# Rotary retention, channel mixing, masked cross-attention and gated feed-forward, 64 sequences

A Trainium2 kernel in raw Bass, and a series of changes to it. Each change is traced through the code, then its result is given.

The kernel takes 64 sequences two at a time and software-pipelines them: one body call runs stages A and B for group u, the masked attention C for group j one behind, and the gated feed-forward D for group i one further behind. PE, ACT, DVE, Pool and the DMA queue each run their own instruction stream, and every order between them comes from a counting semaphore. The chains AB and CD each own two PSUM ring banks whose items alternate over the banks in the order of AB_ITEMS or CD_ITEMS. For an item of index k in its bank, PE's claim waits for the k earlier drains of that iteration, and a reader waits for k + 1 fills. SBUF buffers such as t1, t2 and qk are reused by several stages, guarded by the signals in S and by the rings' fills and drains.

## The inputs

The reference program's inputs, by name, type and shape:

~~~text
x: float32 [64, 128, 256]
ctx_1024: float32 [64, 128, 256]
mask_Bx1x1xS2_if1: int32 [64, 1, 1, 128]
L0_xattn_W_Q: float32 [16, 256, 16]
L0_xattn_W_K: float32 [16, 256, 16]
L0_xattn_W_V: float32 [16, 256, 16]
L0_xattn_g_w: float32 [256, 256]
L0_xattn_g_b: float32 [256]
L0_xattn_out_w: float32 [256, 256]
L0_xattn_out_b: float32 [256]
L0_ffn_W_r: float32 [256, 256]
L0_ffn_W_k: float32 [256, 256]
L0_ffn_W_v: float32 [256, 256]
L0_ffn_mu_r: float32 [256]
L0_ffn_mu_k: float32 [256]
L1_xattn_Wq: float32 [256, 256]
L1_xattn_bq: float32 [256]
L1_xattn_Wk: float32 [256, 256]
L1_xattn_bk: float32 [256]
L1_xattn_Wv: float32 [256, 256]
L1_xattn_bv: float32 [256]
L1_xattn_Wo: float32 [256, 256]
L1_xattn_bo: float32 [256]
L1_ffn_w_gate: int32 [768, 256]
L1_ffn_w_up: int32 [768, 256]
L1_ffn_w_down: int32 [256, 768]
~~~

## The kernel

This version passes the check below. Parts that the changes do not touch are left out, as marked.

~~~python
from contextlib import ExitStack
import concourse.bass as bass
from concourse import mybir
P = 128
SEQ = 64
GS = 2
NG = SEQ // GS
D = 256
NC = D // P
H = 16
HD = D // H
HP = 2 * HD
PAIRS = H // 2
QUADS = H // 4
HID = 768
NHC = HID // P
EPS = 1e-5
NEWTON = 3
NEG = -1e9
F32 = mybir.dt.float32
F32R = mybir.dt.float32r
BF16 = mybir.dt.bfloat16
I32 = mybir.dt.int32
ALU = mybir.AluOpType
ACT = mybir.ActivationFunctionType
AX_X = mybir.AxisListType.X
AB_ITEMS = (["x_T", "ctx_T", "q", "q_rot", "k", "k_rot", "v"] + [f"score{p}" for p in range(PAIRS - 1)]
            + ["gate", f"score{PAIRS - 1}", "c_k", "o_T0", "o_T1", "y_T", "out", "x1_T", "recept", "key", "c_v", "mix"])
CD_ITEMS = (["x_T", "q"] + [f"rough{p}" for p in range(PAIRS)] + ["max_T"]
            + [f"score{p}" for p in range(PAIRS)] + ["o_T0", "o_T1", "y_T", "out", "x3_T"]
            + [f"hidden{i}" for i in range(NHC)])
if len(AB_ITEMS) % 2 or len(CD_ITEMS) % 2:
    raise ValueError("each ring bank has the same number of items in every iteration")
class Signal:
    def __init__(self, sem, per):
        self.sem, self.per = sem, per
    def wait(self, eng, it, count=None):
        eng.wait_ge(self.sem, it * self.per + (self.per if count is None else count))
    def wait_prev(self, eng, it, count=None):
        if isinstance(it, int) and it == 0:
            return
        eng.wait_ge(self.sem, (it - 1) * self.per + (self.per if count is None else count))
class Ring:
    def __init__(self, banks, filled, drained, items):
# ... lines 45 to 47 left out
    def bank(self, name):
        return self.banks[self.where[name][0]]
    def claim(self, pe, it, name):
        b, k = self.where[name]
        if isinstance(it, int) and it * self.per + k == 0:
            return self.banks[b]
        pe.wait_ge(self.drained[b], it * self.per + k)
        return self.banks[b]
    def wait(self, eng, it, name):
        b, k = self.where[name]
        eng.wait_ge(self.filled[b], it * self.per + k + 1)
        return self.banks[b]
    def done(self, eng, it, name):
        b, k = self.where[name]
        eng.wait_ge(self.drained[b], it * self.per + k + 1)
    def fill(self, ins, name):
        ins.then_inc(self.filled[self.where[name][0]], 1)
    def drain(self, ins, name):
        ins.then_inc(self.drained[self.where[name][0]], 1)
def build(nc, io):
    ctx = ExitStack()
    with ctx:
        def sb(name, shape, dt=F32):
            return ctx.enter_context(nc.sbuf_tensor(name, shape, dt))
        def psum(name, shape, dt=F32):
            return ctx.enter_context(nc.psum_tensor(name, shape, dt))
        def sem(name):
            return ctx.enter_context(nc.semaphore(name))
        names = ["a_q", "a_q_rot", "a_k", "a_k_rot", "a_v", "a_gate", "a_out",
                 "b_r", "b_k", "b_v", "c_q", "c_k", "c_v", "c_out"]
        W = {n: (sb(f"{n}_hi", [P, NC, D], F32R), sb(f"{n}_lo", [P, NC, D], F32R)) for n in names}
# ... lines 79 to 96 left out
        COL = {"mu_r": 0, "mu_k": 2, "bq": 4, "bk": 6, "even": 8, "odd": 9}
# ... lines 98 to 107 left out
                self.rstd = sb(f"{n}_rstd", [P, GS])
        class Chain:
            def __init__(self, n):
                self.x_hi = sb(f"{n}_x_hi", [P, NC, GS * P], F32R)
                self.x_lo = sb(f"{n}_x_lo", [P, NC, GS * P], F32R)
                self.t1 = sb(f"{n}_t1", [P, 2 * D])
                self.t2 = sb(f"{n}_t2", [P, 2 * D])
                self.qk = sb(f"{n}_qk", [P, 2, 2 * D])
                self.qv_hi = sb(f"{n}_qv_hi", [P, NC, GS, 2, P], F32R)
                self.qv_lo = sb(f"{n}_qv_lo", [P, NC, GS, 2, P], F32R)
                self.k_hi = sb(f"{n}_k_hi", [P, NC, GS * P], F32R)
                self.k_lo = sb(f"{n}_k_lo", [P, NC, GS * P], F32R)
                self.o_sb = [self.qk[:, 0, :], self.qk[:, 1, :] if n == "ab" else self.t2[:]]
                self.v = sb(f"{n}_v", [P, GS, H, HP])
                self.p = sb(f"{n}_p", [P, 2, GS, 2, P])
                self.y = sb(f"{n}_y", [P, 2, NC, GS * P], F32R)
                self.xb = sb(f"{n}_xb", [P, GS, D])
                self.norm = Norm(n)
                self.ring = [psum(f"{n}_ring{i}", [P, 512]) for i in range(2)]
                self.o = psum(f"{n}_o", [P, QUADS, GS, P])
        AB, CD = Chain("ab"), Chain("cd")
        A0 = Norm("a0")
        sg = sb("sg", [P, GS, D])
        x2 = sb("x2", [P, GS, D])
        xs = sb("xs", [P, NC, GS, P + 1])
# ... lines 133 to 146 left out
        def signals(**per):
            return {n: Signal(sem(n), k) for n, k in per.items()}
        S = signals(
# ... lines 150 to 166 left out
        NLOAD, NDVE_CONST, NACT_CONST = 15, 10, 3
        def flat(x):
            n = len(x.shape)
            names_ = "abcdef"[:n - 1]
            return x[:].rearrange("p " + " ".join(names_) + " -> p (" + " ".join(names_) + ")")
        def raw(x):
            return x.bitcast(F32)
        stepped = sem("stepped")
        def apart(eng):
            eng.sem_inc(stepped, 1)
        stage = [AB.qk[:].rearrange("p a n -> p (a n)"), CD.qk[:].rearrange("p a n -> p (a n)")]
        wf = [flat(AB.v), flat(CD.p)]
        SCALES = {"a_out": 0.5, "b_v": 0.5, "c_q": 0.25}
# ... lines 180 to 187 left out
        def width(part):
            return part[3].shape[1] * part[3].shape[2]
        block = ctx.enter_context(nc.Block())
        def seqs(u):
            return slice(GS * u, GS * u + GS) if isinstance(u, int) else bass.ds(GS * u, GS)
        @block.sync
        def _(sp):
# ... lines 195 to 224 left out
            def store(j):
                S["d_x4"].wait(sp, j)
                sp.dma_start(io["out"][seqs(j)].rearrange("s p c -> p s c"), xo).then_inc(S["out_done"].sem, 16)
            loads(0)
# ... lines 229 to 240 left out
        def _(pe):
# ... lines 242 to 256 left out
            def token_major(bank, n, x_hi, x_lo, chunks=NC):
# ... lines 258 to 267 left out
                return ins
            def transposes(bank, src):
                ins = None
                for c in range(NC):
# ... lines 272 to 274 left out
                return ins
            def scores(ch, bank, p, add_max):
                c, g = p // 4, p % 4
                r = slice(32 * g, 32 * g + 32)
# ... lines 279 to 290 left out
                return ins
            def attend(ch, p):
                ins = None
                for s in range(GS):
                    for par in range(2):
                        h = 2 * p + par
                        j, quad = h % 4, h // 4
                        ins = pe.matmul(ch.o[32 * j:32 * j + 32, quad, s, :], ch.v[:, s, h, :],
                                        ch.p[:, p % 2, s, par, :], start=True, stop=True, skip_group_check=True,
                                        tile_position=(0, 32 * j))
                return ins
            def heads_to_tokens(ch, bank, s):
                ins = None
                for quad in range(QUADS):
                    src = ch.o_sb[quad // 2][:, (quad % 2 * GS + s) * P:(quad % 2 * GS + s + 1) * P]
                    ins = pe.transpose(bank[:, quad * P:(quad + 1) * P], src, ident[:])
                return ins
            def ctx_T(u):
                bank = r_ab.claim(pe, u, "ctx_T")
                S["ctx_in"].wait(pe, u)
                r_ab.fill(transposes(bank, cin[:].rearrange("p s c -> p (s c)")), "ctx_T")
            def x_T(u):
                bank = r_ab.claim(pe, u, "x_T")
                S["a_xhat"].wait(pe, u)
                r_ab.fill(transposes(bank, sg[:].rearrange("p s c -> p (s c)")), "x_T")
            def a_v(u):
                bank = r_ab.claim(pe, u, "v")
                r_ab.done(pe, u, "ctx_T")
                r_ab.fill(token_major(bank, "a_v", c_hi, c_lo), "v")
            def a_gate(u):
                bank = r_ab.claim(pe, u, "gate")
                r_ab.fill(token_major(bank, "a_gate", AB.x_hi, AB.x_lo), "gate")
            def a_proj(u, item, n, hi, lo):
                if item == "q":
                    r_ab.done(pe, u, "x_T")
                r_ab.fill(channel_major(r_ab, u, item, n, hi, lo), item)
# ... lines 327 to 334 left out
            def a_attend(u, p):
                r_ab.done(pe, u, f"score{p}")
                if p == 0:
                    r_ab.done(pe, u, "v")
                    S["a_osb"].wait_prev(pe, u, 1)
                if p == PAIRS // 2:
                    S["a_osb"].wait_prev(pe, u, 2)
                attend(AB, p).then_inc(S["a_pv"].sem, 1)
            def a_o_T(u, s):
                bank = r_ab.claim(pe, u, f"o_T{s}")
                S["a_osb"].wait(pe, u)
                r_ab.fill(heads_to_tokens(AB, bank, s), f"o_T{s}")
            def a_y_T(u):
                bank = r_ab.claim(pe, u, "y_T")
                S["a_yg"].wait(pe, u)
                r_ab.fill(transposes(bank, AB.t2[:]), "y_T")
            def a_out(u):
                bank = r_ab.claim(pe, u, "out")
                r_ab.done(pe, u, "y_T")
                r_ab.fill(token_major(bank, "a_out", AB.y[:, 0], AB.y[:, 1]), "out")
            def x1_T(u):
                bank = r_ab.claim(pe, u, "x1_T")
                S["b_xhat"].wait(pe, u)
# ... lines 358 to 367 left out
            def b_mix(u):
# ... lines 369 to 371 left out
                r_ab.fill(token_major(bank, "b_v", AB.y[:, 0], AB.y[:, 1]), "mix")
            def c_k(u):
                r_ab.fill(channel_major(r_ab, u, "c_k", "c_k", c_hi, c_lo), "c_k")
            def c_v(u):
                bank = r_ab.claim(pe, u, "c_v")
                r_ab.fill(token_major(bank, "c_v", c_hi, c_lo), "c_v")
            def c_x_T(j):
                bank = r_cd.claim(pe, j, "x_T")
                S["c_xhat"].wait(pe, j)
                r_cd.fill(transposes(bank, CD.qk[:, 0, :]), "x_T")
            def c_q(j):
                r_cd.done(pe, j, "x_T")
                r_cd.fill(channel_major(r_cd, j, "q", "c_q", CD.x_hi, CD.x_lo), "q")
            def c_rough(j, p):
                bank = r_cd.claim(pe, j, f"rough{p}")
                if p == 0:
                    S["c_q_hi"].wait(pe, j)
                    S["c_kv"].wait(pe, j)
                    S["c_mask"].wait(pe, j)
                c, g = p // 4, p % 4
                r = slice(32 * g, 32 * g + 32)
                ins = None
                for s in range(GS):
                    dst = bank[:, s * 256:(s + 1) * 256]
                    kv = CD.y[r, :, :, :].rearrange("p v c (s k) -> p v c s k", s=GS)[:, :, c, s, :]
                    pe.matmul(dst, q_hi[r, c, s * P:(s + 1) * P], kv, start=True, stop=False)
                    ins = pe.matmul(dst, sel[:, PAIRS, :], mask_add[:, s * P:(s + 1) * P].rearrange("r (o k) -> r o k", o=1)
                                    .broadcast_to([P, 2, P]), start=False, stop=True)
                r_cd.fill(ins, f"rough{p}")
            def c_max_T(j):
                bank = r_cd.claim(pe, j, "max_T")
                S["c_part1"].wait(pe, j)
                bf = bank[:].bitcast(BF16)
                for s in range(GS):
                    for par in range(2):
                        o = (s * 2 + par) * P
                        ins = pe.transpose(bf[:, o:o + P],
                                           mx_parts[:, s, par, :, :].rearrange("q a b -> q (a b)"), ident_bf[:])
                r_cd.fill(ins, "max_T")
            def c_score(j, p):
                bank = r_cd.claim(pe, j, f"score{p}")
                if p == 0:
                    S["c_qv_hi"].wait(pe, j)
                    S["c_qv_lo"].wait(pe, j)
                    S["c_k_hi"].wait(pe, j)
                    S["c_k_lo"].wait(pe, j)
                    r_cd.done(pe, j, "max_T")
                r_cd.fill(scores(CD, bank, p, True), f"score{p}")
            def c_attend(j, p):
                r_cd.done(pe, j, f"score{p}")
                if p == 0:
                    r_ab.done(pe, j, "c_v")
                    S["d_x4"].wait_prev(pe, j)
                if p == PAIRS // 2:
                    S["c_osb"].wait_prev(pe, j, 2)
                attend(CD, p).then_inc(S["c_pv"].sem, 1)
            def c_o_T(j, s):
                bank = r_cd.claim(pe, j, f"o_T{s}")
                S["c_osb"].wait(pe, j)
                r_cd.fill(heads_to_tokens(CD, bank, s), f"o_T{s}")
            def c_y_T(j):
                bank = r_cd.claim(pe, j, "y_T")
                r_cd.done(pe, j, "o_T0")
                r_cd.done(pe, j, "o_T1")
                r_cd.fill(transposes(bank, CD.t1[:]), "y_T")
# ... lines 437 to 440 left out
            def x3_T(j):
                bank = r_cd.claim(pe, j, "x3_T")
                S["d_xhat"].wait(pe, j)
                r_cd.fill(transposes(bank, CD.t1[:]), "x3_T")
            def d_hidden(j, i):
                item = f"hidden{i}"
                bank = r_cd.claim(pe, j, item)
                if i == 0:
                    r_cd.done(pe, j, "x3_T")
                channel_major(r_cd, j, item, "d_gate", CD.x_hi, CD.x_lo, 1, i * P, bank[:, 0:256])
                r_cd.fill(channel_major(r_cd, j, item, "d_up", CD.x_hi, CD.x_lo, 1, i * P, bank[:, 256:512]), item)
            def d_down(j, i):
                S["d_h_hi"].wait(pe, j, i + 1)
                S["d_h_lo"].wait(pe, j, i + 1)
                acc = CD.o[:, 0:2, :, :].rearrange("p a b c -> p (a b c)")
                w_hi, w_lo = W["d_down"][0][:, i, :], W["d_down"][1][:, i, :]
                for s in range(GS):
                    h_hi = CD.qv_hi[:, i % 2, 0, :, :].rearrange("p a b -> p (a b)")[:, s * P:(s + 1) * P]
                    h_lo = CD.qv_lo[:, i % 2, 0, :, :].rearrange("p a b -> p (a b)")[:, s * P:(s + 1) * P]
                    for k, (h, w) in enumerate(((h_hi, w_hi), (h_lo, w_hi), (h_hi, w_lo))):
                        ins = pe.matmul(acc[:, s * D:(s + 1) * D], h, w,
                                        start=(i == 0 and s == 0 and k == 0), stop=(i == NHC - 1 and k == 2),
                                        skip_group_check=True)
                ins.then_inc(S["d_down"].sem, 1)
            def body(u, j, i):
                ab, c, d = u is not None, j is not None, i is not None
                if ab:
                    x_T(u)
                    ctx_T(u)
                    a_proj(u, "q", "a_q", AB.x_hi, AB.x_lo)
                    a_proj(u, "q_rot", "a_q_rot", AB.x_hi, AB.x_lo)
                    a_proj(u, "k", "a_k", c_hi, c_lo)
                    a_proj(u, "k_rot", "a_k_rot", c_hi, c_lo)
                    a_v(u)
                if d:
                    x3_T(i)
                    d_hidden(i, 0)
                    d_hidden(i, 1)
                    d_down(i, 0)
                    d_hidden(i, 2)
                    d_down(i, 1)
                for p in range(PAIRS + 1):
                    if ab and p < PAIRS:
                        a_score(u, p)
                    if d and p in (0, 2, 4):
                        d_hidden(i, p // 2 + 3)
                        d_down(i, p // 2 + 2)
                    if ab and p == PAIRS - 2:
                        a_gate(u)
                    if c and p == PAIRS - 1:
                        c_q(j)
                    if ab and p > 0:
                        a_attend(u, p - 1)
                    if c and p == 5:
                        c_x_T(j)
                if d:
                    d_down(i, NHC - 1)
                if ab:
                    c_k(u)
                    a_o_T(u, 0)
                    a_o_T(u, 1)
                for p in range(PAIRS):
                    if c:
                        c_rough(j, p)
                if c:
                    c_max_T(j)
                if ab:
                    a_y_T(u)
                for p in range(PAIRS + 1):
                    if c and p < PAIRS:
                        c_score(j, p)
                    if ab and p == 1:
                        a_out(u)
                    if c and p > 0:
                        c_attend(j, p - 1)
                    if ab and p == 4:
                        x1_T(u)
                    if ab and p == PAIRS - 1:
                        b_recept(u)
                if ab:
                    b_key(u)
                if c:
                    c_o_T(j, 0)
                    c_o_T(j, 1)
                if ab:
                    c_v(u)
                if c:
                    c_y_T(j)
                if ab:
                    b_mix(u)
                if c:
                    c_out(j)
            pe.wait_ge(load, 16 * NLOAD)
            pe.wait_ge(mask_prep, 4)
            pe.transpose(AB.ring[0][:, 0:SEQ], CD.t2[0:SEQ, 0:P], ident[0:SEQ, 0:SEQ])
            pe.transpose(AB.ring[0][:, SEQ:2 * SEQ], CD.t2[0:SEQ, P:2 * P], ident[0:SEQ, 0:SEQ]).then_inc(mask_T, 1)
            pe.wait_ge(w_lo_done, len(parts))
            pe.wait_ge(dve_const, NDVE_CONST)
# ... lines 539 to 547 left out
        def _(act):
            def ctx_hi(u):
                bank = r_ab.wait(act, u, "ctx_T")
                act.activation(flat(c_hi), bank[:], ACT.Copy).then_inc(S["a_c_hi"].sem, 1)
            def x_hi(ring, it, item, ch, sig):
                bank = ring.wait(act, it, item)
                act.activation(flat(ch.x_hi), bank[:], ACT.Copy).then_inc(S[sig].sem, 1)
            def values(u):
                bank = r_ab.wait(act, u, "v")
                r_ab.drain(act.activation(AB.v[:, :, :, 0:HD].rearrange("p s h e -> p (s h) e"),
                                          bank[:].rearrange("p (a e) -> p a e", e=HD), ACT.Copy), "v")
            def by_parity(dst, src, par):
                return act.activation(dst[:].rearrange("p c s a t -> p (c s) a t")[:, :, par, :],
                                      src.rearrange("p (a t) -> p a t", t=P), ACT.Copy,
                                      scale=cols[:, COL["even"] + par:COL["even"] + par + 1])
            def qv_high(ch, it, n):
                if n == "a":
                    S["a_qk"].wait(act, it, 1)
                else:
                    r_cd.done(act, it, "q")
                    S["d_down"].wait_prev(act, it)
                for par in range(2):
                    by_parity(ch.qv_hi, ch.qk[:, 0, :], par).then_inc(S[n + "_qv_hi"].sem, 1)
            def c_qv_lo(j):
                S["c_q_lo"].wait(act, j)
                for par in range(2):
                    by_parity(CD.qv_lo, CD.t2[:], par).then_inc(S["c_qv_lo"].sem, 1)
            def a_th(u):
                r_ab.done(act, u, "gate")
                act.activation(AB.t2[:], AB.t1[:], ACT.Tanh, scale=0.5).then_inc(S["a_th"].sem, 1)
            def a_k_hi(u):
                S["a_qk"].wait(act, u, 2)
                act.activation(flat(AB.k_hi), AB.qk[:, 1, :], ACT.Copy).then_inc(S["a_k_hi"].sem, 1)
            def osb(ch, n, it, half_):
                S[n + "_pv"].wait(act, it, 4 * half_ + 4)
                act.activation(ch.o_sb[half_], ch.o[:, 2 * half_:2 * half_ + 2, :, :].rearrange("p a b c -> p (a b c)"),
                               ACT.Copy).then_inc(S[n + "_osb"].sem, 1)
            def a_sq(u, s):
                bank = r_ab.wait(act, u, f"o_T{s}")
                S["a_sg"].wait(act, u)
                act.activation(AB.t1[:, s * D:(s + 1) * D].rearrange("p (h e) -> p h e", e=HD),
                               bank[:].rearrange("p (h e) -> p h e", e=HP)[:, :, 0:HD],
                               ACT.Square).then_inc(S["a_sq"].sem, 1)
            def y_hi(ring, it, ch, n):
                bank = ring.wait(act, it, "y_T")
                act.activation(flat(ch.y[:, 0]), bank[:], ACT.Copy).then_inc(S[n + "_y_hi"].sem, 1)
            def b_xs(u):
                bank = r_ab.wait(act, u, "x1_T")
                r_ab.drain(act.activation(xs[:, :, :, 1:P + 1].rearrange("p c s t -> p (c s) t"),
                                          bank[:].rearrange("p (a t) -> p a t", t=P), ACT.Copy), "x1_T")
            def b_xr_hi(u):
                S["b_xr"].wait(act, u)
                act.activation(flat(AB.x_hi), AB.t2[:], ACT.Copy).then_inc(S["b_xr_hi"].sem, 1)
            def b_xk_hi(u):
                S["b_xk"].wait(act, u)
                act.activation(flat(AB.k_hi), AB.qk[:, 0, :], ACT.Copy).then_inc(S["b_xk_hi"].sem, 1)
            def b_th(u):
                bank = r_ab.wait(act, u, "recept")
                S["b_xr_lo"].wait(act, u)
                r_ab.drain(act.activation(AB.t2[:], bank[:], ACT.Tanh, scale=0.5), "recept")
            def b_relu(u):
                bank = r_ab.wait(act, u, "key")
                act.activation(AB.qk[:, 1, :], bank[:], ACT.Relu).then_inc(S["b_relu"].sem, 1)
            def b_k2_hi(u):
                r_ab.done(act, u, "key")
                act.activation(flat(AB.y[:, 0]), AB.t1[:], ACT.Copy).then_inc(S["b_k2_hi"].sem, 1)
            def plus_bias(ring, j, item, slot, col):
                bank = ring.wait(act, j, item)
                for m in range(NC):
                    ins = act.activation(CD.qk[:, slot, m * 256:(m + 1) * 256], bank[:, m * 256:(m + 1) * 256],
                                         ACT.Identity, bias=col[:, m:m + 1])
                ring.drain(ins, item)
            def c_k_hi(j):
                r_ab.done(act, j, "c_k")
                act.activation(flat(CD.k_hi), CD.qk[:, 1, :], ACT.Copy).then_inc(S["c_k_hi"].sem, 1)
            def c_q_hi(j):
                bank = r_cd.wait(act, j, "q")
                for m in range(NC):
                    act.activation(q_hi[:, m, :], bank[:, m * 256:(m + 1) * 256], ACT.Identity,
                                   bias=bq4[:, m:m + 1]).then_inc(S["c_q_hi"].sem, 1)
            def c_mT(j):
                bank = r_cd.wait(act, j, "max_T")
                r_cd.drain(act.activation(flat(m_T), bank[:].bitcast(BF16)[:, 0:GS * 2 * P], ACT.Copy), "max_T")
            def c_exp(j, p):
                bank = r_cd.wait(act, j, f"score{p}")
                if p == 0:
                    S["c_kcols"].wait(act, j)
# ... lines 635 to 645 left out
            def d_h_hi(j, i):
                r_cd.done(act, j, f"hidden{i}")
                if i >= 2:
                    S["d_down"].wait(act, j, i - 1)
                act.activation(flat(CD.qv_hi[:, i % 2, 0]), CD.t2[:, (i % 2) * 256:(i % 2) * 256 + 256],
                               ACT.Copy).then_inc(S["d_h_hi"].sem, 1)
            def body(u, j, i):
# ... lines 653 to 672 left out
                for p in range(PAIRS):
                    if d and p in (0, 2, 4):
                        d_th(i, p // 2 + 3)
                        d_h_hi(i, p // 2 + 3)
                    if ab and p == 5:
                        osb(AB, "a", u, 0)
                if c:
                    x_hi(r_cd, j, "x_T", CD, "c_x_hi")
                if ab:
                    a_th(u)
                if c:
                    c_q_hi(j)
                if ab:
                    osb(AB, "a", u, 1)
                if c:
                    plus_bias(r_cd, j, "q", 0, bq4)
                if ab:
                    plus_bias(r_ab, u, "c_k", 1, cols[:, COL["bk"]:COL["bk"] + 2])
                if ab:
                    a_sq(u, 0)
                    a_sq(u, 1)
                if c:
                    qv_high(CD, j, "c")
                if c:
                    c_qv_lo(j)
                if ab:
                    y_hi(r_ab, u, AB, "a")
                if c:
                    c_mT(j)
                for p in range(PAIRS):
                    if c:
                        c_exp(j, p)
                    if ab and p == 4:
                        b_xs(u)
                    if c and p == 5:
                        osb(CD, "c", j, 0)
                    if ab and p == 6:
                        b_xr_hi(u)
                        b_xk_hi(u)
                if ab:
                    b_th(u)
                if c:
                    osb(CD, "c", j, 1)
                if ab:
                    b_relu(u)
                    b_k2_hi(u)
                if c:
                    y_hi(r_cd, j, CD, "c")
            act.wait_ge(load, 16 * NLOAD)
            for i, part in enumerate(parts):
                act.wait_ge(w_ready, i + 1)
                act.activation(part[1], wf[i % 2][:, 0:width(part)], ACT.Copy).then_inc(w_hi_done, 1)
            act.wait_ge(mask_T, 1)
            for i in range(2):
                act.activation(key_tab[:, :, i], AB.ring[0][:, i * SEQ:(i + 1) * SEQ], ACT.Copy).then_inc(act_const, 1)
            act.activation(bq4[:], cols[:, COL["bq"]:COL["bq"] + 2], ACT.Copy, scale=0.25).then_inc(act_const, 1)
            act.wait_ge(act_const, NACT_CONST)
            act.wait_ge(v_zero, 1)
            body(0, None, None)
# ... lines 732 to 738 left out
        def _(dve):
# ... lines 740 to 746 left out
            def low(ring, it, item, sig, lo, hi):
                bank = ring.wait(dve, it, item)
                S[sig].wait(dve, it)
                ring.drain(dve.tensor_tensor(lo, bank[:], raw(hi), ALU.subtract), item)
            def table(i):
                return rope[:, i:i + 1, :].broadcast_to([P, 2 * GS, P])
            def rows(x):
                return x.rearrange("p (a t) -> p a t", t=P)
            def a_gate(u):
                bank = r_ab.wait(dve, u, "gate")
                r_ab.drain(dve.tensor_tensor(AB.t1[:].rearrange("p (s n) -> p s n", s=GS), bank[:].rearrange("p (s n) -> p s n", s=GS),
                                             bias[:, 0:1, :].broadcast_to([P, GS, D]), ALU.add), "gate")
            def a_sg(u):
                S["a_th"].wait(dve, u)
                dve.scalar_tensor_tensor(flat(sg), AB.t2[:], 1.0, AB.t1[:], ALU.add, ALU.mult).then_inc(S["a_sg"].sem, 1)
            def a_rotate(u, i):
                item = ("q", "q_rot", "k", "k_rot")[i]
# ... lines 764 to 775 left out
            def c_values(u):
                bank = r_ab.wait(dve, u, "c_v")
                if not (isinstance(u, int) and u == 0):
                    r_cd.wait(dve, u - 1, "o_T1")
                r_ab.drain(dve.tensor_tensor(CD.v[:, :, :, 0:HD], bank[:].rearrange("p (s h e) -> p s h e", s=GS, e=HD),
                                             bias[:, 2:3, :].rearrange("p o (h e) -> p o h e", e=HD).broadcast_to([P, GS, H, HD]),
                                             ALU.add), "c_v")
            def k_low(ch, it, n):
                S[n + "_k_hi"].wait(dve, it)
                dve.tensor_tensor(flat(ch.k_lo), ch.qk[:, 1, :], raw(flat(ch.k_hi)), ALU.subtract).then_inc(S[n + "_k_lo"].sem, 1)
            def a_decay(u, p):
                bank = r_ab.wait(dve, u, f"score{p}")
                if p >= 2:
                    S["a_pv"].wait(dve, u, p - 1)
# ... lines 790 to 795 left out
            def a_ssq(u, s):
                S["a_sq"].wait(dve, u, s + 1)
                dve.tensor_reduce(ssq[:, s, :], AB.t1[:, s * D:(s + 1) * D].rearrange("p (h e) -> p h e", e=HD),
                                  AX_X, ALU.add).then_inc(S["a_ssq"].sem, 1)
            def a_y(u, s):
                bank = r_ab.wait(dve, u, f"o_T{s}")
                S["a_grstd"].wait(dve, u)
                r_ab.drain(dve.tensor_tensor(flat(AB.p[:, 0])[:, s * D:(s + 1) * D].rearrange("p (h e) -> p h e", e=HD), heads(bank),
                                             gn_rstd[:, s, :].rearrange("p (h o) -> p h o", o=1).broadcast_to([P, H, HD]), ALU.mult), f"o_T{s}")
            def residual(ring, it, ch, n):
                bank = ring.wait(dve, it, "out")
                S[n + "_xb"].wait(dve, it)
                ring.drain(dve.tensor_tensor(flat(ch.xb), bank[:], flat(ch.xb), ALU.add), "out")
# ... lines 809 to 844 left out
            def c_kv(j):
                r_ab.done(dve, j, "c_k")
                for par in range(2):
                    dve.tensor_scalar(flat(CD.y[:, par]), CD.qk[:, 1, :], cols[:, COL["even"] + par:COL["even"] + par + 1],
                                      None, ALU.mult).then_inc(S["c_kv"].sem, 1)
            def c_max(j, p):
                bank = r_cd.wait(dve, j, f"rough{p}")
                r_cd.drain(dve.tensor_reduce(mx[:, p, :, :].rearrange("q s a -> q (s a)"),
                                             bank[:].rearrange("q (a k) -> q a k", k=P), AX_X, ALU.max), f"rough{p}")
            def c_parts(j):
                r_cd.done(dve, j, f"rough{PAIRS - 2}")
                r_cd.done(dve, j, f"rough{PAIRS - 1}")
                parts_ = mx_parts[:].rearrange("q s a g r -> q (s a) g r")
                for c in range(NC):
                    m = mx[:, 4 * c:4 * c + 4, :, :].rearrange("q g s a -> q (s a) g")
                    dve.tensor_copy(parts_[:, :, :, c], m).then_inc(S["c_part0"].sem, 1)
                for c in range(NC):
                    m = mx[:, 4 * c:4 * c + 4, :, :].rearrange("q g s a -> q (s a) g")
                    S["c_part0"].wait(dve, j, c + 1)
                    dve.tensor_tensor(parts_[:, :, :, NC + c], m, parts_[:, :, :, c], ALU.subtract).then_inc(S["c_part1"].sem, 1)
# ... lines 865 to 871 left out
            def d_h(j, i):
                bank = r_cd.wait(dve, j, f"hidden{i}")
                half_ = slice((i % 2) * 256, (i % 2) * 256 + 256)
                S["d_th"].wait(dve, j, i + 1)
                dve.scalar_tensor_tensor(CD.t1[:, half_], CD.t1[:, half_], 1.0, bank[:, 0:256], ALU.add, ALU.mult).then_inc(S["d_a"].sem, 1)
                S["d_a"].wait(dve, j, i + 1)
                if i >= 2:
                    S["d_h_lo"].wait(dve, j, i - 1)
                r_cd.drain(dve.tensor_tensor(CD.t2[:, half_], bank[:, 256:512], CD.t1[:, half_], ALU.mult), f"hidden{i}")
            def d_x4(j):
                S["d_down"].wait(dve, j)
                S["out_done"].wait_prev(dve, j)
                dve.scalar_tensor_tensor(xo.rearrange("p s n -> p (s n)"), CD.o[:, 0:2, :, :].rearrange("p a b c -> p (a b c)"), 0.5 / 127.0 ** 3,
                                         flat(CD.xb), ALU.mult, ALU.add).then_inc(S["d_x4"].sem, 1)
            def first_stats(u):
                S["x_in"].wait(dve, u)
                stats(A0, u, "a", xin)
            def body(u, j, i, n=None):
# ... lines 890 to 918 left out
                    if c and p == 1:
                        k_low(CD, j, "c")
                    if d and p in (0, 2, 4):
                        d_h(i, p // 2 + 3)
                    if c and p == 3:
                        c_kv(j)
                    if c and p == 5:
                        low(r_cd, j, "x_T", "c_x_hi", flat(CD.x_lo), flat(CD.x_hi))
                    if ab and p == PAIRS - 2:
                        a_gate(u)
                if ab:
                    a_sg(u)
                if c:
                    c_max(j, 0)
                if ab:
                    a_ssq(u, 0)
                    a_ssq(u, 1)
                if c:
                    for p in range(1, PAIRS):
                        c_max(j, p)
                    c_parts(j)
                if ab:
                    a_y(u, 0)
                    a_y(u, 1)
                if d:
                    d_x4(i)
                if ab:
                    low(r_ab, u, "y_T", "a_y_hi", flat(AB.y[:, 1]), flat(AB.y[:, 0]))
                    residual(r_ab, u, AB, "a")
                    r_ab.done(dve, u, "out")
                    stats(AB.norm, u, "b", AB.xb)
                if n is not None:
                    first_stats(n)
                if ab:
                    b_shift(u)
                    b_lows(u)
                    b_k2(u)
                    b_k2_lo(u)
# ... lines 957 to 973 left out
            dve.wait_ge(load, 16 * NLOAD)
            dve.tensor_copy(ident_bf[:], ident[:]).then_inc(dve_const, 1)
            dve.tensor_copy(flat(sel)[:, 0:PAIRS * P], flat(AB.p)[:, 0:PAIRS * P]).then_inc(dve_const, 1)
            dve.tensor_copy(sel[:, PAIRS, :], CD.t2[:, 0:P]).then_inc(dve_const, 1)
            dve.wait_ge(dve_const, NDVE_CONST)
            m01, add = CD.t2[0:SEQ, 0:P], CD.t2[0:SEQ, P:2 * P]
# ... lines 980 to 986 left out
            for i, part in enumerate(parts):
# ... lines 988 to 1001 left out
                elif n.startswith("d_"):
                    dve.tensor_copy(dst, src.bitcast(I32)).then_inc(w_ready, 1)
                else:
                    dve.tensor_scalar(dst, src, SCALES.get(n, 1.0), None, ALU.mult).then_inc(w_ready, 1)
            dve.wait_ge(w_lo_done, len(parts))
            dve.memset(AB.v[:], 0.0).then_inc(v_zero, 1)
# ... lines 1008 to 1017 left out
        def _(pool):
            def norm(nm, it, n, x, dst):
                S[n + "_aggr"].wait(pool, it)
                apart(pool)
                pool.tensor_scalar(nm.negmean[:], nm.mv[:, :, 0], -1.0, 1.0, ALU.mult, ALU.mult).then_inc(S[n + "_small"].sem, 1)
                pool.tensor_scalar(nm.vareps[:], nm.mv[:, :, 1], EPS, 1.0, ALU.add, ALU.mult).then_inc(S[n + "_small"].sem, 1)
                S[n + "_small"].wait(pool, it)
                pool.tensor_tensor(nm.rstd[:], nm.vareps[:], half[:, 0:GS], ALU.pow).then_inc(S[n + "_rstd"].sem, 1)
                S[n + "_rstd"].wait(pool, it)
                apart(pool)
                for s in range(GS):
                    pool.tensor_scalar(dst[:, s * D:(s + 1) * D], x[:, s, :], nm.negmean[:, s:s + 1], nm.rstd[:, s:s + 1],
                                       ALU.add, ALU.mult).then_inc(S[n + "_xhat"].sem, 1)
            def bias_rows(i):
                return bias[:, i:i + 1, :].broadcast_to([P, GS, D])
            def a_xb(u):
                pool.tensor_tensor(AB.xb[:], xin[:], bias_rows(1), ALU.add).then_inc(S["a_xb"].sem, 1)
            def c_xb(j):
                S["d_x4"].wait_prev(pool, j)
                pool.tensor_tensor(CD.xb[:], x2[:], bias_rows(3), ALU.add).then_inc(S["c_xb"].sem, 1)
            def a_rotated(u, i):
                r_ab.done(pool, u, ("q_rot", "k_rot")[i])
                r_ab.done(pool, u, ("q", "k")[i])
                pool.tensor_tensor(AB.qk[:, i, :], AB.t1[:], AB.t2[:], ALU.add).then_inc(S["a_qk"].sem, 1)
            def c_q_lo(j):
                S["c_q_hi"].wait(pool, j)
                r_cd.done(pool, j, "q")
                S["d_h_lo"].wait_prev(pool, j)
                pool.tensor_tensor(CD.t2[:], CD.qk[:, 0, :], raw(flat(q_hi)), ALU.subtract).then_inc(S["c_q_lo"].sem, 1)
            def a_gn(u):
                S["a_ssq"].wait(pool, u)
                apart(pool)
                pool.tensor_scalar(gn_var[:], ssq[:], 1.0 / HD, EPS, ALU.mult, ALU.add).then_inc(S["a_gvar"].sem, 1)
                pool.tensor_scalar(gn_neg_half[:], ssq[:], -0.5 / HD, -0.5 * EPS, ALU.mult, ALU.add).then_inc(S["a_ghalf"].sem, 1)
                S["a_gvar"].wait(pool, u)
                apart(pool)
                pool.tensor_scalar(gn_rstd[:].bitcast(I32), gn_var[:].bitcast(I32), -0.5, float(0x5F3759DF), ALU.mult, ALU.add).then_inc(S["a_grstd"].sem, 1)
                S["a_ghalf"].wait(pool, u)
                for k in range(NEWTON):
                    S["a_grstd"].wait(pool, u, k + 1)
                    pool.tensor_tensor(gn_sq[:], gn_rstd[:], gn_rstd[:], ALU.mult).then_inc(S["a_gsq"].sem, 1)
                    S["a_gsq"].wait(pool, u, k + 1)
                    pool.tensor_tensor(gn_var[:], gn_sq[:], gn_neg_half[:], ALU.mult).then_inc(S["a_gprod"].sem, 1)
                    S["a_gprod"].wait(pool, u, k + 1)
                    pool.tensor_tensor(gn_sq[:], gn_var[:], one_half[:], ALU.add).then_inc(S["a_gsum"].sem, 1)
                    S["a_gsum"].wait(pool, u, k + 1)
                    pool.tensor_tensor(gn_rstd[:], gn_sq[:], gn_rstd[:], ALU.mult).then_inc(S["a_grstd"].sem, 1)
            def a_yg(u, s):
                r_ab.done(pool, u, f"o_T{s}")
                pool.tensor_tensor(AB.t2[:, s * D:(s + 1) * D], flat(AB.p[:, 0])[:, s * D:(s + 1) * D], sg[:, s, :],
                                   ALU.mult).then_inc(S["a_yg"].sem, 1)
            def d_h_lo(j, i):
                S["d_h_hi"].wait(pool, j, i + 1)
                half_ = slice((i % 2) * 256, (i % 2) * 256 + 256)
                pool.tensor_tensor(flat(CD.qv_lo[:, i % 2, 0]), CD.t2[:, half_], raw(flat(CD.qv_hi[:, i % 2, 0])),
                                   ALU.subtract).then_inc(S["d_h_lo"].sem, 1)
            def body(u, j, i, n=None):
                ab, c, d = u is not None, j is not None, i is not None
                if d:
                    norm(CD.norm, i, "d", CD.xb, CD.t1[:])
                if ab:
                    a_rotated(u, 0)
                    a_rotated(u, 1)
                if d:
                    d_h_lo(i, 0)
                if c:
                    norm(CD.norm, j, "c", x2, CD.qk[:, 0, :])
                if d:
                    d_h_lo(i, 1)
                    d_h_lo(i, 2)
                if ab:
                    a_xb(u)
                if d:
                    d_h_lo(i, 3)
                    d_h_lo(i, 4)
                    d_h_lo(i, 5)
                if c:
                    c_q_lo(j)
                if ab:
                    a_gn(u)
                    a_yg(u, 0)
                    a_yg(u, 1)
                if c:
                    c_xb(j)
                if ab:
                    norm(AB.norm, u, "b", AB.xb, AB.t1[:])
                if n is not None:
                    norm(A0, n, "a", xin, flat(sg))
# ... lines 1106 to 1118 left out
def constants():
# ... lines 1120 to 1130 left out
    for i, sc in enumerate((scale, (f(1.0) / scale).astype(f))):
        c = np.repeat(cos * sc, 2, axis=1)
        s = np.repeat(sin * sc, 2, axis=1) * sign
        rope[:, 2 * i, :] = np.tile(c.T, (P // HD, 1))
        rope[:, 2 * i + 1, :] = np.tile(s.T, (P // HD, 1))
# ... lines 1136 to 1147 left out
def kernel(**inputs):
# ... lines 1149 to 1151 left out
    def heads_out(w):
        return np.ascontiguousarray(np.transpose(w, (1, 0, 2)).reshape(D, D))
    def swap_pairs(w):
        return np.ascontiguousarray(w.reshape(D, D // 2, 2)[:, :, ::-1].reshape(D, D))
    def turned(w):
        return np.ascontiguousarray(np.transpose(w))
# ... lines 1158 to 1173 left out
    io = {n: nc.dram_tensor(f"in_{n}", a.shape, mybir.dt.from_np(a.dtype), kind="ExternalInput").ap() for n, a in arrays.items()}
    io["out"] = nc.dram_tensor("out_x", (SEQ, P, D), F32, kind="ExternalOutput").ap()
# ... lines 1176 to 1179 left out
~~~

## The check

Each version is built for the chip and then run in the instruction-level simulator with its race detector on. The run must end, and the outputs must be finite and agree with the reference within bounds. A version can fail by a data race (a PSUM bank conflict among them), a semaphore race, a deadlock, NaN or inf, wrong values, a read of memory that it has not written, or a refusal by the build. The simulator fills memory that was never written with NaN and refuses most reads of bytes that still belong to an earlier tile.

## Change 1, to the kernel above

~~~diff
--- before.py
+++ after.py
@@ -25,7 +25,7 @@
 ACT = mybir.ActivationFunctionType
 AX_X = mybir.AxisListType.X
 AB_ITEMS = (["x_T", "ctx_T", "q", "q_rot", "k", "k_rot", "v"] + [f"score{p}" for p in range(PAIRS - 1)]
-            + ["gate", f"score{PAIRS - 1}", "c_k", "o_T0", "o_T1", "y_T", "out", "x1_T", "recept", "key", "c_v", "mix"])
+            + ["gate", f"score{PAIRS - 1}", "o_T0", "o_T1", "y_T", "out", "x1_T", "recept", "key", "c_k", "c_v", "mix"])
 CD_ITEMS = (["x_T", "q"] + [f"rough{p}" for p in range(PAIRS)] + ["max_T"]
             + [f"score{p}" for p in range(PAIRS)] + ["o_T0", "o_T1", "y_T", "out", "x3_T"]
             + [f"hidden{i}" for i in range(NHC)])
@@ -117,7 +117,6 @@
                 self.qv_lo = sb(f"{n}_qv_lo", [P, NC, GS, 2, P], F32R)
                 self.k_hi = sb(f"{n}_k_hi", [P, NC, GS * P], F32R)
                 self.k_lo = sb(f"{n}_k_lo", [P, NC, GS * P], F32R)
-                self.o_sb = [self.qk[:, 0, :], self.qk[:, 1, :] if n == "ab" else self.t2[:]]
                 self.v = sb(f"{n}_v", [P, GS, H, HP])
                 self.p = sb(f"{n}_p", [P, 2, GS, 2, P])
                 self.y = sb(f"{n}_y", [P, 2, NC, GS * P], F32R)
@@ -302,8 +301,9 @@
             def heads_to_tokens(ch, bank, s):
                 ins = None
                 for quad in range(QUADS):
-                    src = ch.o_sb[quad // 2][:, (quad % 2 * GS + s) * P:(quad % 2 * GS + s + 1) * P]
-                    ins = pe.transpose(bank[:, quad * P:(quad + 1) * P], src, ident[:])
+                    ins = pe.transpose(bank[:, quad * P:(quad + 1) * P],
+                                       ch.qk[:].rearrange("p a b -> p (a b)")[:, (quad * GS + s) * P:(quad * GS + s + 1) * P],
+                                       ident[:])
                 return ins
             def ctx_T(u):
                 bank = r_ab.claim(pe, u, "ctx_T")
@@ -471,10 +471,12 @@
                     a_proj(u, "q_rot", "a_q_rot", AB.x_hi, AB.x_lo)
                     a_proj(u, "k", "a_k", c_hi, c_lo)
                     a_proj(u, "k_rot", "a_k_rot", c_hi, c_lo)
-                    a_v(u)
                 if d:
                     x3_T(i)
                     d_hidden(i, 0)
+                if ab:
+                    a_v(u)
+                if d:
                     d_hidden(i, 1)
                     d_down(i, 0)
                     d_hidden(i, 2)
@@ -487,25 +489,27 @@
                         d_down(i, p // 2 + 2)
                     if ab and p == PAIRS - 2:
                         a_gate(u)
+                    if d and p == 6:
+                        d_down(i, NHC - 1)
                     if c and p == PAIRS - 1:
                         c_q(j)
                     if ab and p > 0:
                         a_attend(u, p - 1)
                     if c and p == 5:
                         c_x_T(j)
-                if d:
-                    d_down(i, NHC - 1)
-                if ab:
-                    c_k(u)
+                if c:
+                    c_rough(j, 0)
+                    c_rough(j, 1)
+                if ab:
                     a_o_T(u, 0)
                     a_o_T(u, 1)
-                for p in range(PAIRS):
-                    if c:
+                if c:
+                    for p in range(2, PAIRS):
                         c_rough(j, p)
+                if ab:
+                    a_y_T(u)
                 if c:
                     c_max_T(j)
-                if ab:
-                    a_y_T(u)
                 for p in range(PAIRS + 1):
                     if c and p < PAIRS:
                         c_score(j, p)
@@ -523,6 +527,7 @@
                     c_o_T(j, 0)
                     c_o_T(j, 1)
                 if ab:
+                    c_k(u)
                     c_v(u)
                 if c:
                     c_y_T(j)
@@ -565,7 +570,6 @@
                     S["a_qk"].wait(act, it, 1)
                 else:
                     r_cd.done(act, it, "q")
-                    S["d_down"].wait_prev(act, it)
                 for par in range(2):
                     by_parity(ch.qv_hi, ch.qk[:, 0, :], par).then_inc(S[n + "_qv_hi"].sem, 1)
             def c_qv_lo(j):
@@ -580,7 +584,7 @@
                 act.activation(flat(AB.k_hi), AB.qk[:, 1, :], ACT.Copy).then_inc(S["a_k_hi"].sem, 1)
             def osb(ch, n, it, half_):
                 S[n + "_pv"].wait(act, it, 4 * half_ + 4)
-                act.activation(ch.o_sb[half_], ch.o[:, 2 * half_:2 * half_ + 2, :, :].rearrange("p a b c -> p (a b c)"),
+                act.activation(ch.qk[:, half_, :], ch.o[:, 2 * half_:2 * half_ + 2, :, :].rearrange("p a b c -> p (a b c)"),
                                ACT.Copy).then_inc(S[n + "_osb"].sem, 1)
             def a_sq(u, s):
                 bank = r_ab.wait(act, u, f"o_T{s}")
@@ -682,17 +686,14 @@
                     a_th(u)
                 if c:
                     c_q_hi(j)
+                    plus_bias(r_cd, j, "q", 0, bq4)
                 if ab:
                     osb(AB, "a", u, 1)
                 if c:
-                    plus_bias(r_cd, j, "q", 0, bq4)
-                if ab:
-                    plus_bias(r_ab, u, "c_k", 1, cols[:, COL["bk"]:COL["bk"] + 2])
+                    qv_high(CD, j, "c")
                 if ab:
                     a_sq(u, 0)
                     a_sq(u, 1)
-                if c:
-                    qv_high(CD, j, "c")
                 if c:
                     c_qv_lo(j)
                 if ab:
@@ -716,6 +717,9 @@
                 if ab:
                     b_relu(u)
                     b_k2_hi(u)
+                    if not (isinstance(u, int) and u == 0):
+                        r_cd.wait(act, u - 1, "o_T1")
+                    plus_bias(r_ab, u, "c_k", 1, cols[:, COL["bk"]:COL["bk"] + 2])
                 if c:
                     y_hi(r_cd, j, CD, "c")
             act.wait_ge(load, 16 * NLOAD)
@@ -928,20 +932,26 @@
                         a_gate(u)
                 if ab:
                     a_sg(u)
+                if d:
+                    d_x4(i)
                 if c:
                     c_max(j, 0)
+                    c_max(j, 1)
                 if ab:
                     a_ssq(u, 0)
                     a_ssq(u, 1)
                 if c:
-                    for p in range(1, PAIRS):
-                        c_max(j, p)
-                    c_parts(j)
+                    c_max(j, 2)
+                    c_max(j, 3)
+                    c_max(j, 4)
+                    c_max(j, 5)
                 if ab:
                     a_y(u, 0)
                     a_y(u, 1)
-                if d:
-                    d_x4(i)
+                if c:
+                    c_max(j, 6)
+                    c_max(j, 7)
+                    c_parts(j)
                 if ab:
                     low(r_ab, u, "y_T", "a_y_hi", flat(AB.y[:, 1]), flat(AB.y[:, 0]))
                     residual(r_ab, u, AB, "a")
~~~

The change moves the c_k projection late in the iteration, stores both halves of CD's attention output in CD.qk, reorders PE, ACT and DVE work, and drops a d_down wait from qv_high. Two things are to be checked: whether CD.qk[:, 1, :] passes between plus_bias, c_k_hi, k_low, c_kv, osb and heads_to_tokens without overlap, and whether every d_down read of CD.qv_hi precedes qv_high's write.

`plus_bias` for c_k writes CD.qk[:, 1, :] and drains "c_k". `c_k_hi` and `c_kv` wait for that drain, and `k_low` waits for c_k_hi. PE waits for c_kv in `c_rough` and for c_k_hi and c_k_lo in `c_score`, both at p 0, so the three reads end before the CD attends; osb's second half needs c_pv at 8. `c_o_T` waits for c_osb, and quads 2 and 3 read columns 512 to 1023, the half osb wrote. The next `plus_bias` stands behind `r_cd.wait(act, u - 1, "o_T1")`. PE calls both c_o_T ahead of `c_k(u)`, so no circle closes.

PE calls `d_down(i, NHC - 1)` at p 6 and `c_q(j)` at p 7. The sixth d_down waits for six d_h_lo, so Pool's reads of CD.qv_hi are over too. The Trainium skill's page "TensorE: Matmul & The Clock Gate" states that matmuls complete in program order, so the "q" fill follows every d_down read. `qv_high` waits for the drain of "q", which comes from a `plus_bias` that waited for this fill.

Verdict: it passes the check.

Result: the version passed the check.

## Change 2, to the kernel above

~~~diff
--- before.py
+++ after.py
@@ -117,7 +117,7 @@
                 self.qv_lo = sb(f"{n}_qv_lo", [P, NC, GS, 2, P], F32R)
                 self.k_hi = sb(f"{n}_k_hi", [P, NC, GS * P], F32R)
                 self.k_lo = sb(f"{n}_k_lo", [P, NC, GS * P], F32R)
-                self.o_sb = [self.qk[:, 0, :], self.qk[:, 1, :] if n == "ab" else self.t2[:]]
+                self.o_sb = [self.qk[:, 0, :], self.t2[:]]
                 self.v = sb(f"{n}_v", [P, GS, H, HP])
                 self.p = sb(f"{n}_p", [P, 2, GS, 2, P])
                 self.y = sb(f"{n}_y", [P, 2, NC, GS * P], F32R)
~~~

The change makes AB.t2 instead of AB.qk[:, 1, :] the buffer for the second half of the AB chain's attention output. Two things are to be checked: whether a_sg has finished reading the tanh in AB.t2 before osb writes there, and whether heads_to_tokens has read AB.t2 for both o_T0 and o_T1 before a_yg overwrites it.

`a_th` leaves the tanh in AB.t2, and DVE's `a_sg` reads all 512 columns of it. Later on ACT comes `osb(AB, "a", u, 1)`, which now writes the same 512 columns. Its only wait is a_pv at 8, counted by PE's eight attends. Each `a_attend` waits for the drain of its own score item, and DVE issues `a_sg` after its score loop, so the eighth attend can finish while a_sg has yet to read. On ACT, `a_sq` waits for a_sg, but it stands behind this osb. Nothing orders the write after the read: ACT can replace the tanh under DVE and spoil sg, on a chip as well.

`a_yg` writes AB.t2 on Pool after `a_gn`, which waits for both a_ssq increments. The second needs a_sq at 2, and `a_sq(u, 1)` waits for the o_T1 fill, attached to PE's last transpose. Both sets of transposes have read AB.t2 by then, so this place holds. One unordered pair is a_sg and osb on AB.t2, a data race.

Verdict: it fails with a data race.

Result: the version failed with a data race.

~~~text
RaceCondition: Single-core race (core 0)
WRITE(ab_t2) without proper synchronization with prior op READ(ab_t2) which is DVE instruction #64, but this WRITE is only synchronized with DVE instructions through #63.
Prior Instruction I-3743 : DVE TensorScalarPtr wait:S[a_th]>=1 out=[dt.float32@sg_set:[[512, 128], [1, 512]]] in=[dt.float32@ab_t2_set:[[512, 128], [1, 512]], 1, dt.float32@ab_t1_set:[[512, 128], [1, 512]]] op0=AluOpType.add reverse0=False op1=AluOpType.mult reverse1=False apply_transpose=False is_tensor_scalar_addr=False is_scalar_tensor_tensor=True is_tensor_tensor_scan=False negate_second_output=False  update:S[a_sg]++1
[cut]
~~~

## Change 3, to the kernel above

~~~diff
--- before.py
+++ after.py
@@ -25,7 +25,7 @@
 ACT = mybir.ActivationFunctionType
 AX_X = mybir.AxisListType.X
 AB_ITEMS = (["x_T", "ctx_T", "q", "q_rot", "k", "k_rot", "v"] + [f"score{p}" for p in range(PAIRS - 1)]
-            + ["gate", f"score{PAIRS - 1}", "c_k", "o_T0", "o_T1", "y_T", "out", "x1_T", "recept", "key", "c_v", "mix"])
+            + ["gate", f"score{PAIRS - 1}", "o_T0", "o_T1", "c_k", "y_T", "out", "x1_T", "recept", "key", "c_v", "mix"])
 CD_ITEMS = (["x_T", "q"] + [f"rough{p}" for p in range(PAIRS)] + ["max_T"]
             + [f"score{p}" for p in range(PAIRS)] + ["o_T0", "o_T1", "y_T", "out", "x3_T"]
             + [f"hidden{i}" for i in range(NHC)])
~~~

The change moves c_k behind o_T0 and o_T1 in AB_ITEMS and leaves every engine's call order as it was. Two things are to be checked: whether the drained count that PE claims for c_k can be reached before PE issues a_o_T, and whether the filled counts awaited by plus_bias, a_sq and a_y each stand for the fill of their own item.

In the new list gate, o_T0 and c_k are entries 14, 16 and 18, so in bank 0 they have k = 7, 8 and 9. PE still calls `c_k(u)` before `a_o_T(u, 0)`. In iteration 0 the claim for c_k needs 9 drains of bank 0, and eight can exist: x_T, q, k, v, score1, score3, score5 and gate. The ninth is o_T0's, given by `a_y(u, 0)`. That drain needs o_T0 filled, and the fill stands behind the claim in PE's own stream. The circle closes there.

`plus_bias` waits for 10 fills of bank 0 and sees eight. `a_sq(u, 0)` is queued behind it on ACT, so `a_ssq` on DVE waits for a_sq at 1, and a_grstd and `a_y` never come. The counts carry a second fault: a_sq and a_y take fill 9 for o_T0, while in PE's call order fill 9 would be c_k's. Of these three items, only o_T1, ninth on bank 1, keeps its own count. The claim is met first, since c_k is never filled. PE, ACT, DVE and Pool all stop: a deadlock.

Verdict: it deadlocks.

Result: the version deadlocked.

~~~text
DeadlockException: Deadlock detected!
simulate(): machine quiescent with 33 timeline(s) still parked — deadlock:
  core 0 I-2994: parked on SemWait { wait: SyncWait { sync_type: semaphore, id: 100, ant_name: Some("ab_filled0"), wait_mode: sem_ge_imm, wait_value: Some(10), wait_reg: None }, receive_overhead_ns: 8 }
  core 0 I-2995: parked on DeviceAcquire { device: Engine { engine: Activation, component: WAIT_STAGE }, role: OTHER, parts: DeviceParts { mask: 65535, mode: 0 } }
  core 0 I-2997: parked on DeviceAcquire { device: Engine { engine: Activation, component: WAIT_STAGE }, role: OTHER, parts: DeviceParts { mask: 65535, mode: 0 } }
  core 0 I-3745: parked on SemWait { wait: SyncWait { sync_type: semaphore, id: 127, ant_name: Some("a_sq"), wait_mode: sem_ge_imm, wait_value: Some(1), wait_reg: None }, receive_overhead_ns: 7 }
[cut]
~~~

## Change 4, to the kernel above

~~~diff
--- before.py
+++ after.py
@@ -302,8 +302,9 @@
             def heads_to_tokens(ch, bank, s):
                 ins = None
                 for quad in range(QUADS):
-                    src = ch.o_sb[quad // 2][:, (quad % 2 * GS + s) * P:(quad % 2 * GS + s + 1) * P]
-                    ins = pe.transpose(bank[:, quad * P:(quad + 1) * P], src, ident[:])
+                    ins = pe.transpose(bank[:, quad * P:(quad + 1) * P],
+                                       ch.qk[:].rearrange("p a b -> p (a b)")[:, (quad * GS + s) * P:(quad * GS + s + 1) * P],
+                                       ident[:])
                 return ins
             def ctx_T(u):
                 bank = r_ab.claim(pe, u, "ctx_T")
@@ -471,7 +472,6 @@
                     a_proj(u, "q_rot", "a_q_rot", AB.x_hi, AB.x_lo)
                     a_proj(u, "k", "a_k", c_hi, c_lo)
                     a_proj(u, "k_rot", "a_k_rot", c_hi, c_lo)
-                    a_v(u)
                 if d:
                     x3_T(i)
                     d_hidden(i, 0)
~~~

The change makes heads_to_tokens read its source from ch.qk rather than ch.o_sb, and deletes the a_v call from PE's body. Two things are to be checked: whether the r_ab item "v" is still filled for values and for later claims of its bank, and whether CD.qk[:, 1, :] holds the second half that osb writes through CD.o_sb.

`a_v` was the only call that filled "v", entry 6 of AB_ITEMS and fourth in bank 0. In iteration 0 bank 0 now gets x_T, q and k: three fills and three drains. `values` on ACT, the one drainer of "v", waits for a fourth fill. On PE score0 goes to bank 1 and needs three drains there, from ctx_T, q_rot and k_rot. score1 is entry 8, in bank 0 with k = 4, so its claim needs four drains. The fourth drain must come from `values`, and the fourth fill could come only from score1, behind its claim. Neither moves: a deadlock.

osb writes CD's second half through `self.t2[:]`, while quads 2 and 3 of heads_to_tokens now read columns 512 to 1023 of CD.qk. There `plus_bias` leaves the c_k projection, so heads 8 to 15 of stage C would be wrong. In AB, o_sb[1] is qk[:, 1, :] and the read is unchanged. This second fault would be met later, because `body(0, None, None)` runs no C work and the ring stops inside it.

Verdict: it deadlocks.

Result: the version deadlocked.

~~~text
DeadlockException: Deadlock detected!
simulate(): machine quiescent with 24 timeline(s) still parked — deadlock:
  core 0 I-257: parked on DeviceAcquire { device: Engine { engine: PE, component: WAIT_STAGE }, role: OTHER, parts: DeviceParts { mask: 65535, mode: 0 } }
  core 0 I-257: parked on SemWait { wait: SyncWait { sync_type: semaphore, id: 102, ant_name: Some("ab_drained0"), wait_mode: sem_ge_imm, wait_value: Some(4), wait_reg: None }, receive_overhead_ns: 29 }
  core 0 I-258: parked on DeviceAcquire { device: Engine { engine: PE, component: WAIT_STAGE }, role: OTHER, parts: DeviceParts { mask: 65535, mode: 0 } }
  core 0 I-259: parked on DeviceAcquire { device: Engine { engine: PE, component: WAIT_STAGE }, role: OTHER, parts: DeviceParts { mask: 65535, mode: 0 } }
[cut]
~~~

## Change 5, to the kernel above

~~~diff
--- before.py
+++ after.py
@@ -1042,7 +1042,6 @@
             def c_q_lo(j):
                 S["c_q_hi"].wait(pool, j)
                 r_cd.done(pool, j, "q")
-                S["d_h_lo"].wait_prev(pool, j)
                 pool.tensor_tensor(CD.t2[:], CD.qk[:, 0, :], raw(flat(q_hi)), ALU.subtract).then_inc(S["c_q_lo"].sem, 1)
             def a_gn(u):
                 S["a_ssq"].wait(pool, u)
~~~

The change removes c_q_lo's wait on the previous iteration's d_h_lo semaphore, ahead of its write to CD.t2. Two things are to be checked: whether d_h_lo's last reads of CD.t2 are ordered before that write by the remaining waits or Pool's own order, and whether d_h_hi's reads of CD.t2 on ACT are complete by then.

`d_h_lo(i, 5)` reads CD.t2[:, 256:512], and `c_q_lo(j)`, with j = i + 1, is the next Pool call and writes all 512 columns. Its remaining waits, c_q_hi and the drain of "q", both descend from PE's fill of "q". PE calls `c_q(j)` at p 7. Ahead of it stands `d_down(i, 4)`, which waits for d_h_lo at 5; `d_down(i, NHC - 1)`, which waits for six, comes after the loop. Five of the six reads are ordered before the write, and the sixth is not. The Trainium skill's "GPSIMD Engine Reference" page states that completion gates only what waits on the semaphore, not the next Pool instruction. By that page each core works its own 16 partitions of both instructions in turn, so a chip would not be harmed; the check's rule is broken.

`d_h_hi(i, 5)` reads the same half on ACT. `d_h_lo(i, 5)` waits for six d_h_hi ahead of c_q_lo on Pool's queue, so ACT's reads are over. The unordered pair on CD.t2 is d_h_lo(i, 5) and c_q_lo, a data race.

Verdict: it fails with a data race.

Result: the version failed with a data race.

~~~text
RaceCondition: Single-core race (core 0)
WRITE(cd_t2) without proper synchronization with prior op READ(cd_t2) which is Pool instruction #120, but this WRITE is only synchronized with Pool instructions through #119.
Prior Instruction I-4965 :  PL TensorTensor wait:S[d_h_hi]>=R[Pool_tmp_4962] out=[dt.float32r@cd_qv_lo_set+512:[[1024, 128], [1, 256]]] in=[dt.float32@cd_t2_set+256:[[512, 128], [1, 256]], dt.float32@cd_qv_hi_set+512:[[1024, 128], [1, 256]]] op=AluOpType.subtract  update:S[d_h_lo]++1
Current Instruction I-4972 :  PL TensorTensor wait:S[cd_drained1]>=R[Pool_tmp_4969] out=[dt.float32@cd_t2_set:[[512, 128], [1, 512]]] in=[dt.float32@cd_qk_set:[[1024, 128], [1, 512]], dt.float32@q_hi_set:[[512, 128], [1, 512]]] op=AluOpType.subtract  update:S[c_q_lo]++1
~~~

## Change 6, on top of change 1

~~~diff
--- before.py
+++ after.py
@@ -1052,7 +1052,6 @@
             def c_q_lo(j):
                 S["c_q_hi"].wait(pool, j)
                 r_cd.done(pool, j, "q")
-                S["d_h_lo"].wait_prev(pool, j)
                 pool.tensor_tensor(CD.t2[:], CD.qk[:, 0, :], raw(flat(q_hi)), ALU.subtract).then_inc(S["c_q_lo"].sem, 1)
             def a_gn(u):
                 S["a_ssq"].wait(pool, u)
@@ -1083,10 +1082,11 @@
                                    ALU.subtract).then_inc(S["d_h_lo"].sem, 1)
             def body(u, j, i, n=None):
                 ab, c, d = u is not None, j is not None, i is not None
+                if ab:
+                    a_rotated(u, 0)
                 if d:
                     norm(CD.norm, i, "d", CD.xb, CD.t1[:])
                 if ab:
-                    a_rotated(u, 0)
                     a_rotated(u, 1)
                 if d:
                     d_h_lo(i, 0)
~~~

The change removes c_q_lo's wait on d_h_lo and moves a_rotated(u, 0) ahead of the d norm in Pool's body. Two things are to be checked: whether c_q_hi's signal, through the "q" fill and PE's order after d_down, places every d_h_lo read of CD.t2 before c_q_lo's write, and whether "q" and "q_rot" can drain before d_xhat is signalled.

In the version it starts from, PE calls `d_down(i, NHC - 1)` at p 6 and `c_q(j)` at p 7. That d_down waits `S["d_h_lo"].wait(pe, j, i + 1)` with i = 5, so all six Pool reads of CD.t2 are complete when PE passes it. The "q" fill comes later on PE, `c_q_hi` on ACT waits for the fill, and `c_q_lo` waits for c_q_hi. This chain puts every d_h_lo read before the write. Each d_h_lo waited for its d_h_hi, so ACT's reads are covered too.

`a_rotated(u, 0)` waits for q and q_rot, the second drains of banks 0 and 1. The d norm's outgoing signal is d_xhat, awaited by `x3_T(i)` on PE. PE calls q, q_rot, k and k_rot before x3_T, and k and k_rot, with index 2 in their banks, need two drains of each bank. The second of them is q's in bank 0 and q_rot's in bank 1, so both come before PE reaches x3_T. x_T's a_xhat was made at the end of Pool's previous body. Pool passes `a_rotated(u, 0)` and then runs the d norm.

Verdict: it passes the check.

Result: the version passed the check.
